# Vision block: convolutions, patch sorting, selective scan, attention, routed experts

A Trainium2 kernel in raw Bass, and a series of changes to it. Each change is traced through the code, then its result is given.

The kernel processes each image in phases: convolutions and a score-based ordering of patches, a selective scan over 8 chunks of 512 columns with 16 states, attention, and a mixture of experts. All phases share one SBUF arena of 44032 fp32 columns, cut into views by `k.at`, and eight PSUM banks reached through `k.bank`. Each phase is a block in which every engine runs its own instruction stream, ordered against the other engines by named semaphores from `k.sem`. In the scan, counters such as `sc_s` start with a credit, so that early waits on ring buffers pass without a special case. A phase ends with `clear`, an all-engine barrier that also resets the semaphores, except the `but` lowest-numbered ones.

## The inputs

The reference program's inputs, by name, type and shape:

~~~text
x: float32 [4, 128, 64, 64]
L0_conv_pe: float32 [4096, 128]
L0_conv_norm_g: float32 [128]
L0_conv_norm_b: float32 [128]
L0_conv_conv1_w: float32 [128, 1, 3, 3]
L0_conv_conv1_b: float32 [128]
L0_conv_ca1_w: float32 [32, 128]
L0_conv_ca2_w: float32 [128, 32]
L0_conv_conv2_w: float32 [128, 1, 3, 3]
L0_conv_conv2_b: float32 [128]
L0_conv_head_w: float32 [1, 128]
L0_conv_head_b: float32 [1]
L0_conv_in_proj_w: float32 [512, 128]
L0_conv_conv1d_w: float32 [256, 4]
L0_conv_conv1d_b: float32 [256]
L0_conv_x_proj_w: float32 [40, 256]
L0_conv_dt_proj_w: float32 [256, 8]
L0_conv_dt_proj_b: float32 [256]
L0_conv_A_log: float32 [256, 16]
L0_conv_D: float32 [256]
L0_conv_out_proj_w: float32 [128, 256]
L1_attn_W_qkv: float32 [128, 384]
L1_attn_W_out: float32 [128, 128]
L1_attn_b_out: float32 [128]
L1_ffn_router_w: float32 [128, 8]
L1_ffn_router_b: float32 [8]
L1_ffn_expert_w: float32 [8, 128, 128]
L1_ffn_expert_b: float32 [8, 128]
~~~

## The kernel

This version passes the check below. Parts that the changes do not touch are left out, as marked.

~~~python
import numpy as np
import concourse.bass as bass
from concourse import mybir
from contextlib import ExitStack
F32, BF16, F16, I32 = mybir.dt.float32, mybir.dt.bfloat16, mybir.dt.float16, mybir.dt.int32
ALU, ACT, AX = mybir.AluOpType, mybir.ActivationFunctionType, mybir.AxisListType
B, C, H, W = 4, 128, 64, 64
L = H * W
PS = 4
NP_ = (H // PS) * (W // PS)
TT = NP_ // 128
OFF = PS * PS
NT = TT * OFF
DI, DS, DR, DC = 2 * C, 16, C // 16, 4
HD = DI // 128
CH = 512
NCH = L // CH
PW = W + 2
HEADS, DH = 4, 32
SCALE = 10.0
NE = 8
SPLIT = 4096.0
SAFE = 60.0
ARENA = 44032
class Chain:
    def __init__(self, eng, sem):
        self.eng, self.sem, self.n = eng, sem, 0
    def __call__(self, ins):
        self.n += 1
        ins.then_inc(self.sem, 1)
        self.eng.wait_ge(self.sem, self.n)
class Kernel:
    def __init__(self, nc, ctx, ins, out, batches=B):
# ... lines 34 to 36 left out
        def sb(name, shape, dt=F32):
            return ctx.enter_context(nc.sbuf_tensor(name, shape, dt))
# ... lines 39 to 73 left out
        self.ps = ctx.enter_context(nc.psum_tensor("ps", [128, 8 * CH], F32))
    def sem(self, name):
        if name not in self.sems:
            self.sems[name] = self.ctx.enter_context(self.nc.semaphore(name))
        return self.sems[name]
    def clear(self, but=0):
        nums = sorted(s.num for s in self.sems.values())
        self.nc.all_engine_barrier(sems_to_clear=range(nums[but], nums[-1] + 1))
    def ready_table(self, act, func, n):
        if n > 1:
            act.wait_ge(self.sem("table_ready"), n - 1)
        act.activation(self.small[:, S_WARM:S_WARM + 1], self.ones[:, 0:1], func).then_inc(self.sem("table_ready"), 1)
    def load_x(self, sp, b, done):
        for i in range(4):
            sp.dma_start(self.at(X_AT + i * L // 4, L // 4), self.ins["x"][b, :, i * L // 4:(i + 1) * L // 4]).then_inc(done, 16)
        sp.wait_ge(done, 64)
    def bank(self, n, cols=CH, at=0):
        return self.ps[:, n * CH + at:n * CH + at + cols]
    def at(self, off, n):
        return self.R[:, off:off + n]
C_B1, C_B2, C_G, C_NB, C_HB, C_CB, C_DTB, C_D, C_ONE, C_BO = 0, 1, 2, 3, 4, 5, 7, 9, 11, 12
def patch_order(image, t, y):
    rows = H // TT
    v = image[:, t * rows * W:(t + 1) * rows * W].rearrange("p (h y w x) -> p y x h w", y=PS, w=W // PS, x=PS)
    return v[:, y]
def patch_tiles(tiles, t, y):
    n = PS * 128
    at = (t * PS + y) * n
    return tiles[:, at:at + n].rearrange("p (x h w) -> p x h w", x=PS, w=W // PS)
def setup(k):
# ... lines 104 to 106 left out
    def col(name, at):
        return (k.cols[:, at:at + 1], w[name].rearrange("(p a) -> p a", a=1))
# ... lines 109 to 137 left out
    with nc.Block() as block:
# ... lines 139 to 148 left out
        def _(pool):
# ... lines 150 to 164 left out
            for w in range(2):
                v = k.pick[:, w, :, 64 * w:64 * w + 64].rearrange("p h (g r) -> p h g r", g=2)
                step(pool.affine_select(out=v, in_=v, compare_op=ALU.not_equal, fill=1.0,
                                        base=0, pattern=[[-32, HEADS], [0, 2], [-1, 32]], channel_multiplier=1))
            step(pool.iota(k.iota[:, :], [[1, NP_]], base=0, channel_multiplier=0, allow_small_or_imprecise_dtypes=True))
            step(pool.iota(k.rank8[:, :], [[-1, NE]], base=NE, channel_multiplier=0, allow_small_or_imprecise_dtypes=True))
# ... lines 171 to 175 left out
            step(pool.affine_select(out=v, in_=v, compare_op=ALU.not_equal, fill=1.0,
                                    base=0, pattern=[[-32, NCH // 2], [-1, 2], [0, 32]], channel_multiplier=1))
            step(pool.memset(k.owin[:, :], 0.0))
            step(pool.memset(k.owin[:, 1:2], 1.0))
            step(pool.memset(k.ones[:, :], 1.0))
            step(pool.memset(k.cols[:, C_ONE:C_ONE + 1], 1.0))
        @block.vector
        def _(dve):
            for t in (k.hwin[:, :], k.xpw[:, :, :], k.dtw[:, :], k.expb[:, :, :], k.small[:, :], k.routw[:, :]):
                dve.memset(t, 0.0).then_inc(zeroed, 1)
# ... lines 186 to 192 left out
            for h in range(HD):
                step(act.mul(k.dmat[:, h, :], k.ident[:, :], k.cols[:, C_D + h:C_D + h + 1]))
    k.clear(but=1)
X_AT, PAD1_AT, PAD2_AT, FEAT_AT, SQ_AT, XT_AT, PE_AT, X1_AT, XP_AT, DIAG_AT = 39936, 4096, 8704, 13312, 17408, 21504, 25600, 29696, 33800, 37896
def score_and_sort(k, b):
    nc = k.nc
    x = k.at(X_AT, L)
    pad = [k.at(o, PW * PW).rearrange("p (h w) -> p h w", w=PW) for o in (PAD1_AT, PAD2_AT)]
    inner = [p[:, 1:H + 1, 1:W + 1] for p in pad]
    feat, sq, xp = k.at(FEAT_AT, L), k.at(SQ_AT, L), k.at(XP_AT, L)
    NG, PT, RG = 4, 4, H // 4
    S = k.small
    stats = S[:, 0:48].rearrange("p (n s) -> p n s", s=6)
    mv, g2, gm, rstd, t0, t1 = S[:, 48:50], S[:, 50:52], S[:, 52:53], S[:, 53:54], S[:, 54:55], S[:, 55:56]
    csum, ctot, hid, ca = S[:, 56:56 + NG], S[:, 64:65], S[0:C // 4, 65:66], S[:, 66:67]
    colv, rank = S[:, 68:70], S[:, 70:72]
    diag = k.at(DIAG_AT, 2 * PT * 128).rearrange("p (i t n) -> p i t n", i=2, t=PT)
    work = k.at(X1_AT, 4096)
    rows = [work[:, i * CH:(i + 1) * CH] for i in range(6)]
    bd = work[:, 3072:3072 + NP_].rearrange("p (n q) -> p n q", q=32)
    smb, junk = work[:, 3328:3328 + NP_], work[:, 3584:3584 + NP_]
    pe_in, stored = k.sem("pe_in"), k.sem("stored")
    border, gn_in, gn_sum, gn_var, gn_std, xn = (k.sem(n) for n in ("borders_zero", "gn_in", "gn_sum", "gn_var", "gn_std", "xn_ready"))
    conv, taps_s = k.sem("conv_mm"), k.sem("taps_added")
    gelu = [k.sem("gelu1_done"), k.sem("gelu2_done")]
    csm, hmm, hre, amm, ca_s, sums, sq_s = (k.sem(n) for n in ("csum_ready", "hid_mm", "hid_relu", "att_mm", "att_ready", "channel_sums", "squares"))
    head, sigs, pv, bd_s, bc, pm, pt = (k.sem(n) for n in ("head_mm", "sigmoids", "pv_ready", "scores_spread", "scores_bcast", "perm_ready", "permt_mm"))
    vch, diag_s = k.sem("v_chain"), k.sem("diag_ready")
    xt, pe_t = k.at(XT_AT, L), k.at(PE_AT, L)
    x1v = k.at(X1_AT, L).rearrange("p (s o) -> p o s", o=OFF)
    tr, xt_s, xtr, std, nrm, pmm = (k.sem(n) for n in ("tr_done", "tokens_stats", "var_ready", "std_ready", "norm_done", "perm_mm"))
    st = k.at(SQ_AT, NT * 6).rearrange("p (n s) -> p n s", s=6)
    tmv = k.at(SQ_AT + 192, NT * 2).rearrange("p (n s) -> p n s", s=2)
    rs = k.at(SQ_AT + 256, NT)
    token_bank = [4, 5, 0, 1, 2, 3, 4, 5]
    def tap(i, g, j):
        return pad[i][:, RG * g + j // 3:RG * g + j // 3 + RG, j % 3:j % 3 + W]
    def pair(i, g):
        return (NG * i + g) % 3
    def group(t, g):
        return t[:, g * RG * W:(g + 1) * RG * W].rearrange("p (h w) -> p h w", w=W)
    with nc.Block() as block:
        @block.sync
        def _(sp):
            pe_v = k.ins["pe"].rearrange("(t h y w x) c -> t y h w (x c)", t=TT, y=PS, w=W // PS, x=PS)
            dst = k.at(PE_AT, L).rearrange("p (t y n) -> p t y n", t=TT, y=PS)
            for t in range(TT):
                for y in range(PS):
                    for h in range(8):
                        sp.dma_start(dst[16 * h:16 * h + 16, t, y, :], pe_v[t, y, h]).then_inc(pe_in, 16)
            sp.wait_ge(pe_in, 16 * TT * PS * 8)
        @block.gpsimd
        def _(pool):
            for p in pad:
                pool.memset(p[:, 0:PW:PW - 1, :], 0.0).then_inc(border, 1)
                pool.memset(p[:, 1:H + 1, 0:PW:PW - 1], 0.0).then_inc(border, 1)
            pool.wait_ge(xn, 1)
            for t in range(TT):
                for y in range(PS):
                    pool.tensor_scalar(patch_tiles(xp, t, y), patch_order(x, t, y), gm, rstd, ALU.subtract, ALU.mult)\
                        .then_inc(k.sem("patches_ready"), 1)
        @block.vector
        def _(dve):
            step = Chain(dve, vch)
            for n in range(2):
                for t in range(PT):
                    dve.tensor_scalar(diag[:, n, t, :], k.ident[:, :], k.convw[:, n, t:t + 1], None, ALU.mult).then_inc(diag_s, 1)
            for n in range(NCH):
                step(dve.bn_stats(stats[:, n, :], x[:, n * CH:(n + 1) * CH]))
# ... lines 262 to 277 left out
            def taps(i, g):
                dve.wait_ge(conv, NG * i + g + 1)
                for j in range(PT, 9):
                    if j > PT:
                        dve.wait_ge(taps_s, (NG * i + g) * (9 - PT) + (j - PT))
                    ins = dve.scalar_tensor_tensor(group(feat, g), tap(i, g, j), k.convw[:, i, j:j + 1],
                                                   group(k.ps, pair(i, g)) if j == PT else group(feat, g), ALU.mult, ALU.add)
                    ins.then_inc(taps_s, 1)
            for g in range(NG):
                taps(0, g)
            dve.wait_ge(stored, 32)
            dve.wait_ge(sums, 2)
            step(dve.tensor_copy(rows[0], k.bank(6)))
            step(dve.scalar_tensor_tensor(rows[1], rows[0], -1.0 / C, rows[0], ALU.mult, ALU.mult))
            dve.tensor_tensor(rows[1], k.bank(7), rows[1], ALU.add).then_inc(pv, 1)
            taps(1, 0)
            dve.wait_ge(gelu[0], NG)
            step(dve.reduce_sum(ctot, csum, axis=AX.X))
            dve.tensor_scalar(ctot, ctot, 1.0 / L, None, ALU.mult).then_inc(csm, 1)
# ... lines 297 to 302 left out
            for g in range(NT // 4):
# ... lines 304 to 307 left out
                for i in range(4 * g, 4 * g + 4):
                    dve.bn_stats(st[:, i, :], xt[:, i * 128:(i + 1) * 128]).then_inc(xt_s, 1)
            dve.wait_ge(xt_s, NT)
            for i in range(NT):
                dve.bn_aggr(tmv[:, i, :], st[:, i, :]).then_inc(xt_s, 1)
            dve.wait_ge(xt_s, 2 * NT)
            dve.tensor_scalar(rs, tmv[:, :, 1], 1e-5, None, ALU.add).then_inc(xtr, 1)
            dve.wait_ge(sigs, 2)
            step(dve.tensor_scalar(rows[3], rows[3], 0.3, None, ALU.mult))
# ... lines 317 to 339 left out
        def _(act):
            act.wait_ge(gn_var, 1)
            act.activation(rstd, t0, ACT.Sqrt).then_inc(gn_std, 1)
            act.wait_ge(xn, 1)
            act.activation(sq.rearrange("p (h w) -> p h w", w=W), inner[0], ACT.Square).then_inc(sq_s, 1)
            act.wait_ge(border, 4)
            for g in range(NG):
                act.wait_ge(taps_s, (g + 1) * (9 - PT))
                act.activation(pad[1][:, 1 + RG * g:1 + RG * g + RG, 1:W + 1], group(feat, g), ACT.Gelu,
                               bias=k.cols[:, C_B1:C_B1 + 1], accum_out=csum[:, g:g + 1]).then_inc(gelu[0], 1)
            act.wait_ge(amm, 1)
            act.activation(ca, k.bank(7, 1), ACT.Sigmoid).then_inc(ca_s, 1)
            act.wait_ge(ca_s, 1)
            for g in range(NG):
                act.wait_ge(taps_s, (NG + g + 1) * (9 - PT))
                act.activation(group(feat, g), group(feat, g), ACT.Gelu, scale=ca, bias=k.cols[:, C_B2:C_B2 + 1]).then_inc(gelu[1], 1)
            act.wait_ge(head, 1)
            act.wait_ge(stored, 32)
            act.activation(rows[2], k.bank(6), ACT.Sigmoid, bias=k.cols[:, C_HB:C_HB + 1]).then_inc(sigs, 1)
            act.wait_ge(pv, 1)
            act.activation(rows[3], rows[1], ACT.Sigmoid, scale=10.0 / (C - 1)).then_inc(sigs, 1)
            act.wait_ge(xtr, 1)
            act.activation(rs, rs, ACT.Sqrt).then_inc(std, 1)
            for g in range(OFF // 2):
                act.wait_ge(pmm, g + 1)
# ... lines 365 to 367 left out
        def _(pe):
            pe.wait_ge(gn_in, 1)
            pe.matmul(k.bank(0, 2), k.group[:, :, :].rearrange("p a b -> p (a b)"), g2, start=True, stop=True).then_inc(gn_sum, 1)
            pe.wait_ge(diag_s, 2 * PT)
            pe.wait_ge(xn, 1)
            def taps(i, g):
                job = NG * i + g
                if i == 1:
                    pe.wait_ge(gelu[0], min(g + 2, NG))
                if job >= 3:
                    pe.wait_ge(taps_s, (job - 3) * (9 - PT) + 1)
                for n in range(2):
                    for j in range(PT):
                        last = pe.matmul(k.bank(pair(i, g) * 2 + n).rearrange("p (h w) -> p h w", w=W), diag[:, i, j, :],
                                         tap(i, g, j)[:, n * RG // 2:(n + 1) * RG // 2, :], start=j == 0, stop=j == PT - 1)
                last.then_inc(conv, 1)
            def over_channels(bank, window, rhs):
                for a in range(2):
                    for b in range(NCH // 2):
                        last = pe.matmul(bank[32 * b:32 * b + 32, :], window[:, 1 - a:33 - a], rhs(2 * b + a),
                                         start=a == 0, stop=a == 1, tile_position=(0, 32 * b))
                return last
            for g in range(NG):
                taps(0, g)
            over_channels(k.bank(6), k.owin, lambda n: pad[0][:, 1 + n * RG // 2:1 + (n + 1) * RG // 2, 1:W + 1]).then_inc(sums, 1)
            pe.wait_ge(sq_s, 1)
            over_channels(k.bank(7), k.owin, lambda n: sq[:, n * CH:(n + 1) * CH]).then_inc(sums, 1)
            taps(1, 0)
            taps(1, 1)
            pe.wait_ge(csm, 1)
            pe.wait_ge(pv, 1)
            pe.matmul(k.bank(6, 1)[0:C // 4, :], k.ca1[:, :], ctot, start=True, stop=True).then_inc(hmm, 1)
            taps(1, 2)
            pe.wait_ge(hre, 1)
            pe.matmul(k.bank(7, 1), k.ca2[:, :], hid, start=True, stop=True).then_inc(amm, 1)
            taps(1, 3)
            def token_tiles(g):
                if g < 6:
                    pe.wait_ge(taps_s, (2 * NG - 3 + g // 2) * (9 - PT) + 1)
                else:
                    pe.wait_ge(k.sem("tokens_embedded"), g - 5)
                pe.wait_ge(k.sem("patches_ready"), g + 1)
                for i in range(4):
                    at = g * CH + 128 * i
                    last = pe.transpose(k.bank(token_bank[g], 128, 128 * i), xp[:, at:at + 128], k.ident[:, :])
                last.then_inc(tr, 1)
            for g in range(6):
                token_tiles(g)
            pe.wait_ge(gelu[1], NG)
            over_channels(k.bank(6), k.hwin, lambda n: feat[:, n * CH:(n + 1) * CH]).then_inc(head, 1)
            token_tiles(6)
            token_tiles(7)
            pe.wait_ge(bd_s, 1)
            pe.matmul(k.bank(3, NP_), k.ones[:, :], bd.rearrange("p n q -> p (n q)"), start=True, stop=True).then_inc(bc, 1)
            for t in range(TT):
                pe.wait_ge(pm, t + 1)
                for u in range(TT):
                    last = pe.transpose(k.bank(7, 128, NP_ * u + 128 * t), k.perm[:, t, 128 * u:128 * u + 128], k.ident[:, :])
            last.then_inc(pt, 1)
            pe.wait_ge(nrm, NT)
            for o in range(0, OFF, 2):
                if o == OFF - 2:
                    pe.wait_ge(k.sem("permt_ready"), 1)
                for oo in (o, o + 1):
                    for t in range(TT):
                        last = pe.matmul(k.bank(o // 2, NP_, (oo % 2) * NP_), xt[:, (t * OFF + oo) * 128:(t * OFF + oo + 1) * 128],
# ... lines 434 to 436 left out
XC_AT, SZ_AT, DBC_AT, XI_AT = 0, 8192, 16384, 20480
STEPS_AT = 33792
def halves(t):
    return t.rearrange("p (h n) -> p h n", h=HD)
class Steps:
    def __init__(self, k, dt_banks):
        self.k, self.dt_banks = k, dt_banks
        at = [STEPS_AT]
        def take(cols):
            at[0] += cols
            return k.at(at[0] - cols, cols)
        self.dt, self.u = [take(HD * CH) for _ in range(2)], [take(HD * CH) for _ in range(2)]
        self.ab, self.onep, self.rx = take(HD * CH), take(HD * CH), take(HD * CH)
# ... lines 450 to 458 left out
    def credit_first(self, eng):
        for s, n in ((self.dt_mm, HD), (self.ab_s, 2), (self.e_s, 1), (self.w_s, 1), (self.q_s, 1), (self.ln_s, 1), (self.rx_s, 2),
                     (self.l1_s, 1), (self.dt_s, 2), (self.hi_s, 1), (self.mid_s, 1), (self.r_s, 1), (self.pc_s, 1)):
            eng.sem_inc(s, n)
    def tensor_dt(self, pe, c, h):
        k = self.k
        pe.matmul(k.bank(self.dt_banks[h]), k.dtw[:, h * 128:(h + 1) * 128], self.dbc[:, cols_of(c)], start=True, stop=True)\
            .then_inc(self.dt_mm, 1)
    def scalar_abs(self, act, c, h):
        k = self.k
        act.wait_ge(self.dt_mm, c * HD + (h + 1))
        bank, bias = k.bank(self.dt_banks[h]), k.cols[:, C_DTB + h:C_DTB + h + 1]
        act.activation(halves(self.ab)[:, h, :], bank, ACT.Abs, bias=bias).then_inc(self.ab_s, 1)
        act.activation(halves(self.rx)[:, h, :], bank, ACT.Relu, bias=bias).then_inc(self.rx_s, 1)
    def scalar_exp(self, act, c):
        act.wait_ge(self.ab_s, c * 2 + 2)
        act.activation(self.ab, self.ab, ACT.Exp, scale=-1.0).then_inc(self.e_s, 1)
    def scalar_one_plus(self, act, c):
        act.wait_ge(self.e_s, c + 1)
        act.wait_ge(self.pc_s, c + 1)
        act.activation(self.onep, self.ab, ACT.Identity, bias=self.k.cols[:, C_ONE:C_ONE + 1]).then_inc(self.w_s, 1)
    def scalar_log(self, act, c):
        act.wait_ge(self.q_s, c + 1)
        act.activation(self.onep, self.onep, ACT.Ln).then_inc(self.ln_s, 1)
    def scalar_high(self, act, c, q):
        act.activation(self.pieces[q][0:96, :], self.dbc[0:96, cols_of(c)], ACT.Copy).then_inc(self.hi_s, 1)
    def scalar_middle(self, act, c, q):
        act.wait_ge(self.r_s, c + 1)
        act.activation(self.pieces[q][0:64, :], self.rest[0:64, :], ACT.Copy).then_inc(self.mid_s, 1)
    def vector_rounding(self, dve, c):
        dve.wait_ge(self.w_s, c + 1)
        dve.scalar_tensor_tensor(self.ab, self.onep, 1.0, self.ab, ALU.subtract, ALU.subtract).then_inc(self.q_s, 1)
    def pool_wait(self, pool, sem, value):
        pool.wait_ge(sem, value)
        pool.sem_inc(self.k.sem("pool_waits_met"), 1)
    def pool_remainder(self, pool, c, q):
        self.pool_wait(pool, self.hi_s, c + 1)
        pool.tensor_tensor(self.rest[0:64, :], self.dbc[0:64, cols_of(c)], self.pieces[q][0:64, :], ALU.subtract).then_inc(self.r_s, 1)
    def pool_low(self, pool, c, q):
        self.pool_wait(pool, self.mid_s, c + 1)
        pool.tensor_tensor(self.pieces[q][0:32, :], self.rest[0:32, :], self.pieces[q][0:32, :], ALU.subtract).then_inc(self.pc_s, 1)
# ... lines 500 to 550 left out
            def keep_xi(c):
                for h in range(HD):
                    act.wait_ge(xi_mm, c * HD + (h + 1))
                    act.activation(xi[:, h, cols_of(c, CH, DC - 1)], k.bank(h), ACT.Copy).then_inc(xi_ev, 1)
            def silu_x(c):
                for h in range(HD):
                    act.wait_ge(tap_s, c * (HD * DC) + (HD * (DC - 1) + h + 1))
                    act.activation(xc[:, h, cols_of(c)], xc[:, h, cols_of(c)], ACT.Silu,
                                   bias=k.cols[:, C_CB + h:C_CB + h + 1]).then_inc(xc_s, 1)
            def silu_z(c):
                for h in range(HD):
                    act.wait_ge(z_mm, c * HD + (h + 1))
                    act.activation(sz[:, h, cols_of(c)], k.bank(2 + h), ACT.Silu).then_inc(z_ev, 1)
            def keep_dbc(c):
                act.wait_ge(xp_mm, c + 1)
                act.activation(dbc[:, cols_of(c)], k.bank(4), ACT.Copy).then_inc(xp_ev, 1)
            for s, n in ((xi_ev, HD), (z_ev, HD), (xp_ev, 1)):
                act.sem_inc(s, n)
            def body(c):
                keep_xi(c)
                silu_x(c - 1)
                silu_z(c)
                keep_dbc(c - 1)
# ... lines 574 to 624 left out
def cols_of(c, n=CH, at=0):
    return slice(c * n + at, (c + 1) * n + at) if isinstance(c, int) else bass.ds(c * n + at, n)
def scan(k):
    nc = k.nc
    B_BANK, C_BANK, DA_BANK, Y_BANK = 0, 1, 2, 6
# ... lines 630 to 639 left out
    def da(s, h):
        return k.bank(DA_BANK + HD * (s % 2) + h)
# ... lines 642 to 649 left out
    def first(c):
        return isinstance(c, int) and c == 0
    with nc.Block() as block:
        @block.tensor
        def _(pe):
            def total(c, s):
                pe.wait_ge(hc_s, c * DS + (s + 5))
                if s == 0:
                    pe.wait_ge(fin_s, c + 1)
# ... lines 659 to 663 left out
            def body(c, q, more):
                pe.wait_ge(pc_s, c + 1)
                for s in range(DS):
# ... lines 667 to 670 left out
                    if more and 1 <= s <= HD:
                        pe.wait_ge(rx_s, c * HD + (s + HD))
                    pe.matmul(k.bank(C_BANK), k.sel[:, DS + s, :], pieces[q], start=True, stop=True).then_inc(c_mm, 1)
                    if s >= 4:
                        total(c, s - 4)
# ... lines 676 to 684 left out
        def _(act):
            def body(c, q, more):
                act.wait_ge(dt_s, c * 2 + 1)
                for s in range(DS):
                    n = c * DS + s
                    for h in range(HD):
                        act.wait_ge(sc_s, c * (2 * DS) + (2 * s + h + 5))
                        act.activation(da(s, h), halves(dt[q])[:, h, :], ACT.Exp, scale=k.amat[:, h, s:s + 1]).then_inc(da_s, 1)
                    act.wait_ge(c_mm, n + 1)
# ... lines 694 to 709 left out
        def _(pool):
            def wait(sem, value):
                steps.pool_wait(pool, sem, value)
            def body(c, q, more):
                for s in range(DS):
                    wait(sc_s, c * (2 * DS) + (2 * s + 2 + 8))
                    pool.tensor_copy(k.hlast[:, s, :, :], halves(hb[s % 4])[:, :, CH - 1:CH]).then_inc(hl_s, 1)
                    wait(cs_s, c * DS + (s + 2))
                    wait(y_mm, c * DS + (s + 1))
                    pool.tensor_tensor(halves(g[s % 4]), halves(hb[s % 4]), cs[s % 4].unsqueeze(1).broadcast_to([128, HD, CH]),
                                       ALU.mult).then_inc(hc_s, 1)
                    if more and s == 0:
                        steps.pool_remainder(pool, c + 1, 1 - q)
                    if more and s == 5:
                        steps.pool_low(pool, c + 1, 1 - q)
                    if more and s in (10, 11, 12):
                        steps.pool_softplus(pool, c + 1, 1 - q, (10, 11, 12).index(s))
            pool.memset(k.hlast[:, :, :, :], 0.0).then_inc(k.sem("h_zero"), 1)
            pool.wait_ge(k.sem("h_zero"), 1)
            pool.sem_inc(hl_s, DS)
            pool.sem_inc(hc_s, 4)
            chunks(body, pool)
        @block.vector
        def _(dve):
            def inject(c, q, s):
                if s == 0:
                    dve.wait_ge(dt_s, c * 2 + 2)
                dve.wait_ge(b_mm, c * DS + (s + 1))
                dve.wait_ge(sc_s, c * (2 * DS) + (2 * s + 6))
                dve.tensor_tensor(halves(dbx[s % 2]), halves(u[q]), k.bank(B_BANK).unsqueeze(1).broadcast_to([128, HD, CH]),
                                  ALU.mult).then_inc(dbx_s, 1)
            def finish(c):
                dve.wait_ge(y_mm, c * DS + (DS + 4))
                dve.tensor_tensor(sz[:, :, cols_of(c)], k.bank(Y_BANK, 2 * CH).rearrange("p (h n) -> p h n", h=HD), sz[:, :, cols_of(c)],
                                  ALU.mult).then_inc(fin_s, 1)
            def body(c, q, more):
                inject(c, q, 0)
                for s in range(DS):
                    n = c * DS + s
                    dve.wait_ge(hl_s, n + (DS - 3))
                    dve.wait_ge(hc_s, n + 1)
                    dve.wait_ge(dbx_s, n + 2)
                    for h in range(HD):
                        dve.wait_ge(da_s, c * (2 * DS) + (2 * s + h + 1))
                        dve.tensor_tensor_scan(halves(hb[s % 4])[:, h, :], da(s, h), halves(dbx[s % 2])[:, h, :],
                                               k.hlast[:, s, h, :], ALU.mult, ALU.add).then_inc(sc_s, 1)
                        if h == 0 and s < DS - 1:
                            inject(c, q, s + 1)
                    if more and s == 8:
                        steps.vector_rounding(dve, c + 1)
                    if s == 2 and not first(c):
                        finish(c - 1)
            dve.sem_inc(dbx_s, 1)
            dve.sem_inc(cs_s, 1)
            dve.sem_inc(sc_s, 8)
            dve.sem_inc(fin_s, 1)
            dve.sem_inc(y_mm, 4)
            steps.credit_first(dve)
            chunks(body, dve)
            finish(NCH - 1)
    k.clear()
T_AT = 20480
def unsort(k, b):
    nc = k.nc
    y = k.at(SZ_AT, HD * L).rearrange("p (h n) -> p h n", h=HD)
    om, x, xp, t1 = k.at(DBC_AT, L), k.at(0, L), k.at(4096, L), k.at(T_AT, L)
    x_in, xp_s, o_mm, o_ev, t_mm = (k.sem(n) for n in ("x_in", "patches_ready", "outproj_mm", "outproj_read", "unsort_mm"))
    t_ev = k.sem("tokens_ready")
    with nc.Block() as block:
        @block.sync
        def _(sp):
            for i in range(4):
                sp.dma_start(x[:, i * 1024:(i + 1) * 1024], k.ins["x"][b, :, i * 1024:(i + 1) * 1024]).then_inc(x_in, 16)
        @block.gpsimd
        def _(pool):
            pool.wait_ge(x_in, 64)
            for t in range(TT):
                for r in range(PS):
                    pool.tensor_copy(patch_tiles(xp, t, r), patch_order(x, t, r)).then_inc(xp_s, 1)
# ... lines 789 to 810 left out
        def _(act):
            for g in range(0, NT // 4):
                act.wait_ge(o_mm, g + 1)
                act.activation(om[:, g * CH:(g + 1) * CH], k.bank(g), ACT.Copy).then_inc(o_ev, 1)
        @block.vector
        def _(dve):
            for g in range(NT // 4):
                dve.wait_ge(t_mm, g + 1)
                dve.tensor_copy(t1[:, g * CH:(g + 1) * CH], k.bank(g)).then_inc(t_ev, 1)
                dve.wait_ge(t_ev, g + 1)
                tile_stats(k, dve, g, TN_AT, T_AT)
    k.clear()
def tile_stats(k, dve, g, tn_at, x_at):
    x = k.at(x_at, L)
    st = k.at(tn_at, NT * 6).rearrange("p (n s) -> p n s", s=6)
    for i in range(4 * g, 4 * g + 4):
        dve.bn_stats(st[:, i, :], x[:, i * 128:(i + 1) * 128]).then_inc(k.sem("ln_stats"), 1)
def normalize(k, dve, act, tn_at, x_at, eps):
    x, tn = k.at(x_at, L), k.at(tn_at, L)
    S = k.small
# ... lines 831 to 834 left out
    if act is not None:
        act.wait_ge(var_s, 1)
        act.activation(rs, rs, ACT.Sqrt).then_inc(std_s, 1)
        return
    for i in range(NT):
        dve.bn_aggr(mv[:, i, :], st[:, i, :]).then_inc(st_s, 1)
    dve.wait_ge(st_s, NT)
    dve.tensor_scalar(rs, mv[:, :, 1], eps, None, ALU.add).then_inc(var_s, 1)
    dve.wait_ge(std_s, 1)
    dve.reciprocal(rs, rs).then_inc(st_s, 1)
    dve.wait_ge(st_s, NT + 1)
    for i in range(NT):
        dve.tensor_scalar(tn[:, i * 128:(i + 1) * 128], x[:, i * 128:(i + 1) * 128], mv[:, i, 0:1], rs[:, i:i + 1],
                          ALU.subtract, ALU.mult).then_inc(tn_s, 1)
TN_AT, TNT_AT = 24576, 28672
QF_AT, KF_AT, KH_AT, KL_AT, QH_AT, QL_AT = 0, 4096, 8192, 10240, 40960, 24576
QS_AT, KS_AT, V_AT, SUM_AT, RL_AT = 0, 32768, 16384, 26624, 43008
S_MV, S_SSQ, S_MAX, S_SC, S_U, S_PART, S_WARM = 0, 100, 102, 104, 106, 112, 149
def stack_heads(k, sp, to, high_at, low_at, high_groups, a, b, done):
    hi, lo = (k.at(at, L // 2).bitcast(F16) for at in (high_at, low_at))
    stack = k.at(to, 2 * L).bitcast(F16).rearrange("p (h n) -> p h n", h=HEADS)
    for g in range(4):
        src = hi if g in high_groups else lo
        for h in range(HEADS):
            sp.dma_start(stack[32 * g:32 * g + 32, h, a:b], src[32 * h:32 * h + 32, a:b]).then_inc(done, 16)
def qkv(k):
    nc = k.nc
    K_, Q_ = 0, 1
# ... lines 863 to 870 left out
    S = k.small
# ... lines 872 to 876 left out
    NG = NT // 4
    with nc.Block() as block:
        @block.tensor
        def _(pe):
# ... lines 881 to 885 left out
            for m in (K_, Q_):
                at = (1 - m) * C
                for c in range(NCH):
                    if m == K_:
                        pe.wait_ge(tr_ev, NG)
                    else:
                        pe.wait_ge(sq_s, c + 1)
                    pe.matmul(k.bank(c), k.wqkv[:, at:at + C], tnt[:, c * CH:(c + 1) * CH], start=True, stop=True).then_inc(mm, 1)
            for g in range(NG):
                pe.wait_ge(sq_s, NCH + g + 1)
                for i in range(4 * g, 4 * g + 4):
                    last = pe.matmul(k.ps[:, i * 128:(i + 1) * 128], tnt[:, i * 128:(i + 1) * 128], k.wqkv[:, 2 * C:3 * C], start=True, stop=True)
# ... lines 898 to 908 left out
        def _(act):
            def root(m):
                act.wait_ge(ss_s, m + 1)
                act.activation(sc[:, m:m + 1], ssq[:, m:m + 1], ACT.Sqrt).then_inc(root_s, 1)
            normalize(k, None, act, TN_AT, T_AT, 1e-5)
            for g in range(NG):
                act.wait_ge(tr, g + 1)
                act.activation(tnt[:, g * CH:(g + 1) * CH], k.bank(g), ACT.Copy).then_inc(tr_ev, 1)
            for m in (K_, Q_):
                for c in range(NCH):
                    act.wait_ge(mm, m * NCH + c + 1)
                    act.activation(full[m][:, c * CH:(c + 1) * CH], k.bank(c), ACT.Copy).then_inc(kept, 1)
                    act.activation(square[m][:, c * CH:(c + 1) * CH], k.bank(c), ACT.Square,
                                   accum_out=part[:, 0, m, c:c + 1]).then_inc(sq_s, 1)
                    if m == Q_ and c == 2:
                        root(K_)
            root(Q_)
            for g in range(NG):
                act.wait_ge(vmm, g + 1)
                act.activation(v[:, g * CH:(g + 1) * CH], k.bank(g), ACT.Copy).then_inc(vev, 1)
            act.wait_ge(split_s, 3)
            for h in range(HEADS):
                act.wait_ge(q0_mm, h + 1)
                act.activation(qstack[:, h, 0:CH], k.bank(h), ACT.Copy).then_inc(k.sem("q0_stacked"), 1)
        @block.vector
        def _(dve):
            normalize(k, dve, None, TN_AT, T_AT, 1e-5)
            step = Chain(dve, k.sem("v_chain"))
            def split(m, a, b):
                step(dve.tensor_scalar(hi[m][:, a:b], full[m][:, a:b], sc[:, m:m + 1], None, ALU.mult))
                dve.scalar_tensor_tensor(lo[m][:, a:b], full[m][:, a:b], sc[:, m:m + 1], hi[m][:, a:b], ALU.mult, ALU.subtract)\
                    .then_inc(split_s, 1)
            for m in (K_, Q_):
                for c in range(NCH):
                    dve.wait_ge(sq_s, m * NCH + c + 1)
                    dve.reduce_max(part[:, 1, m, c:c + 1], square[m][:, c * CH:(c + 1) * CH], axis=AX.X).then_inc(k.sem("maxima"), 1)
                dve.wait_ge(k.sem("maxima"), (m + 1) * NCH)
                dve.reduce_sum(ssq[:, m:m + 1], part[:, 0, m, :], axis=AX.X).then_inc(ss_s, 1)
                step(dve.reduce_max(mx[:, m:m + 1], part[:, 1, m, :], axis=AX.X))
                s, x = sc[:, m:m + 1], mx[:, m:m + 1]
                dve.wait_ge(root_s, m + 1)
                step(dve.tensor_scalar(s, s, 1e-12, None, ALU.max))
                step(dve.reciprocal(s, s))
                step(dve.scalar_tensor_tensor(x, x, s, s, ALU.mult, ALU.mult))
                step(dve.tensor_scalar(s, s, SPLIT, None, ALU.mult))
                dve.wait_ge(kept, (m + 1) * NCH)
                if m == K_:
                    split(m, 0, L)
                else:
                    split(m, 0, CH)
                    split(m, CH, L)
            dve.tensor_tensor(u, mx[:, 0:1], mx[:, 1:2], ALU.mult).then_inc(root_s, 1)
            dve.wait_ge(umm, 1)
            dve.tensor_scalar(k.flag[0:1, 0:1], k.bank(4, 1)[0:1, :], (SAFE / SCALE) ** 2 / C, None, ALU.is_gt).then_inc(k.sem("flag"), 1)
        @block.sync
        def _(sp):
            sp.wait_ge(split_s, 1)
            stack_heads(k, sp, KS_AT, KH_AT, KL_AT, (0, 2), 0, L, stacked)
            sp.wait_ge(stacked, 4 * HEADS * 16)
    k.clear()
def attend(k):
    qs, ks = (k.at(a, 2 * L).bitcast(F16).rearrange("p (h n) -> p h n", h=HEADS) for a in (QS_AT, KS_AT))
    v, ao = k.at(V_AT, L), k.at(TNT_AT, L)
    probs = [k.at(8192 + i * 2 * CH, 2 * CH) for i in range(8)]
    acc = [k.at(SUM_AT + i * 2 * CH, 2 * CH) for i in range(2)]
    rl = k.at(RL_AT, CH)
    NJ, NPAIR = L // 128, 2 * (L // 128)
    s_mm, exp_s, pv_s, acc_s, l_mm, l_s, norm_s = (k.sem(n) for n in (
        "scores_mm", "probs_ready", "pv_mm", "probs_summed", "sums_mm", "sums_inverse", "chunk_normed"))
    O, LS = 6, 7
    group = [p % 3 for p in range(NPAIR - 1)] + [1]
    direct = [j for j in range(NJ) if j % 6 == 5]
    NA = NPAIR - 2 * len(direct)
    def summed(c, p):
        before, p = (0, p + NPAIR) if p < 0 else (NA, p)
        return c * NA + (before + sum(i // 2 not in direct for i in range(p + 1)))
    def tensor(pe):
        def ones_by(t, start, stop):
            for h in range(HEADS):
                last = pe.matmul(k.ps[32 * h:32 * h + 32, LS * CH:(LS + 1) * CH], k.ones[:, 0:32],
                                 t[h // 2][:, (h % 2) * CH:(h % 2 + 1) * CH], start=start, stop=stop, tile_position=(0, 32 * h))
            return last
        def weigh(c, j):
            pe.wait_ge(exp_s, c * NPAIR + (2 * j + 2 + 3))
            if j == 0:
                pe.wait_ge(norm_s, c + 1)
            if j in direct:
                ones_by([probs[(2 * j + a) % 8] for a in range(2)], j == direct[0], False)
            for h in range(HEADS):
                last = pe.matmul(k.ps[32 * h:32 * h + 32, O * CH:(O + 1) * CH], v[:, j * 128 + 32 * h:j * 128 + 32 * h + 32],
                                 probs[(2 * j + h // 2) % 8][:, (h % 2) * CH:(h % 2 + 1) * CH],
                                 start=j == 0, stop=j == NJ - 1, tile_position=(0, 32 * h))
            last.then_inc(pv_s, 1)
        def finish(c):
            pe.wait_ge(acc_s, summed(c, NPAIR - 1))
            ones_by(acc, False, True).then_inc(l_mm, 1)
# ... lines 1005 to 1023 left out
        body(0, True)
        pe.wait_ge(k.sem("q_rest"), 4 * HEADS * 16)
        with pe.Fori(1, NCH) as c:
            body(c, False)
# ... lines 1028 to 1058 left out
def attend_guarded(k):
# ... lines 1060 to 1066 left out
    NJ, NPAIR, NR = L // 128, 2 * (L // 128), HEADS * CH // 128
# ... lines 1068 to 1070 left out
    O, LS = 6, 7
    def tensor(pe):
        def weigh(c, j):
# ... lines 1074 to 1078 left out
            last.then_inc(pv_s, 1)
        pe.wait_ge(k.sem("q_rest"), 4 * HEADS * 16)
        with pe.Fori(0, NCH) as c:
            pe.wait_ge(norm_s, c + 1)
            for r in range(NR):
# ... lines 1084 to 1088 left out
                last.then_inc(row_mm, 1)
                pe.wait_ge(diag_s, c * NR + (r + 1))
                pe.matmul(k.bank(0, 128), k.ones[:, :], diag, start=True, stop=True).then_inc(spread_mm, 1)
            pe.wait_ge(mb_s, c * NR + (NR + 1))
            for j in range(NJ):
                for a in range(2):
                    p = 2 * j + a
                    pe.wait_ge(shift_s, c * NPAIR + (p + 1 if p >= 3 else 3))
                    for e in range(2):
                        h = 2 * a + e
# ... lines 1099 to 1109 left out
    def scalar(act):
        with act.Fori(0, NCH) as c:
            for p in range(NPAIR):
                act.wait_ge(shift_s, c * NPAIR + (p + 1 + 3))
                act.activation(probs[p % 4], probs[p % 4], ACT.Exp, scale=SCALE / SPLIT ** 2).then_inc(exp_s, 1)
    def vector(dve):
# ... lines 1116 to 1119 left out
        with dve.Fori(0, NCH) as c:
            for r in range(NR):
# ... lines 1122 to 1124 left out
                dve.wait_ge(max_s, c * NR + (r + 1))
                dve.tensor_scalar(diag, k.ident[:, :], mcol, None, ALU.mult).then_inc(diag_s, 1)
                dve.wait_ge(spread_mm, c * NR + (r + 1))
                dve.tensor_copy(mb[:, h, 128 * i:128 * i + 128], k.bank(0, 128)).then_inc(mb_s, 1)
# ... lines 1129 to 1136 left out
            for p in range(NPAIR):
# ... lines 1138 to 1142 left out
                dve.tensor_tensor(probs[p % 4].rearrange("p (e n) -> p e n", e=2),
                                  k.bank(2 * (p % 3), 2 * CH).rearrange("p (e n) -> p e n", e=2),
                                  mb[:, 2 * a:2 * a + 2, :], ALU.subtract).then_inc(shift_s, 1)
                if p >= 1:
                    add(p - 1)
# ... lines 1148 to 1171 left out
        def _(act):
            for c in range(NCH):
                act.wait_ge(o_mm, c + 1)
                act.activation(ot[:, cols_of(c)], k.bank(c), ACT.Identity, bias=k.cols[:, C_BO:C_BO + 1]).then_inc(o_ev, 1)
        @block.vector
        def _(dve):
            for g in range(NT // 4):
                dve.wait_ge(t_mm, g + 1)
                dve.tensor_tensor(t1[:, g * CH:(g + 1) * CH], t1[:, g * CH:(g + 1) * CH], k.bank(g), ALU.add).then_inc(t_s, 1)
                dve.wait_ge(t_s, g + 1)
                tile_stats(k, dve, g, TN_AT, T_AT)
    k.clear()
def attention(k):
    guarded, bounded = attend_guarded(k), attend(k)
    with k.nc.Block() as block:
        @block.sync
        def _(sp):
            stack_heads(k, sp, QS_AT, QH_AT, QL_AT, (0, 1), CH, L, k.sem("q_rest"))
            sp.wait_ge(k.sem("q_rest"), 4 * HEADS * 16)
        @block.tensor
        def _(pe):
# ... lines 1193 to 1216 left out
def ffn(k, b):
# ... lines 1218 to 1232 left out
    NG = NT // 4
    def pair(i):
        return (i + 1) % 4
    def spread(col):
        return col.unsqueeze(2).broadcast_to([128, NT, NE])
    with nc.Block() as block:
# ... lines 1239 to 1256 left out
            def experts(i):
                for hb in range(2):
                    last = pe.matmul(k.bank(2 * pair(i) + hb), tnt[:, i * 128:(i + 1) * 128],
                                     k.expw[:, hb * 4:hb * 4 + 4, :].rearrange("p e c -> p (e c)"), start=True, stop=True)
                last.then_inc(emm, 1)
# ... lines 1262 to 1300 left out
            def halve(i, n):
                t = prod[i % 4]
                pool.tensor_tensor(t[:, 0:n, :], t[:, 0:n, :], t[:, n:2 * n, :], ALU.add).then_inc(hs, 1)
# ... lines 1304 to 1341 left out
            def finish(i):
                dve.wait_ge(hs, min(2 * i + 3, 2 * NT))
                t = prod[i % 4]
                tile = t1[:, i * 128:(i + 1) * 128]
                dve.tensor_tensor(tile, tile, t[:, 0, :], ALU.add).then_inc(ts, 1)
                dve.wait_ge(ts, 2 * i + 1)
                dve.tensor_tensor(tile, tile, t[:, 1, :], ALU.add).then_inc(ts, 1)
# ... lines 1349 to 1359 left out
        def _(sp):
            with sp.If(b < B - 1):
                k.load_x(sp, (b + 1) % B, k.sem("x_in"))
            sp.wait_ge(fe, NG // 2)
            sp.dma_start(k.out[b, :, 0:L // 2], img[:, 0:L // 2]).then_inc(out_s, 16)
            sp.wait_ge(fe, NG)
            sp.dma_start(k.out[b, :, L // 2:L], img[:, L // 2:L]).then_inc(out_s, 16)
    k.clear(but=1)
# ... lines 1368 to 1381 left out
            def _(sp):
                sp.wait_ge(k.sem("stored"), 32)
TRANSPOSED = {
# ... lines 1385 to 1387 left out
def kernel(**inputs):
# ... lines 1389 to 1396 left out
    ins = {n: nc.dram_tensor(n, a.shape, mybir.dt.from_np(a.dtype), kind="ExternalInput").ap() for n, a in arrays.items()}
    out = nc.dram_tensor("out", (B, C, L), F32, kind="ExternalOutput").ap()
# ... lines 1399 to 1402 left out
~~~

## The check

Each version is built for the chip and then run in the instruction-level simulator with its race detector on. The run must end, and the outputs must be finite and agree with the reference within bounds. A version can fail by a data race (a PSUM bank conflict among them), a semaphore race, a deadlock, NaN or inf, wrong values, a read of memory that it has not written, or a refusal by the build. The simulator fills memory that was never written with NaN and refuses most reads of bytes that still belong to an earlier tile.

## Change 1, to the kernel above

~~~diff
--- before.py
+++ after.py
@@ -217,13 +217,15 @@
     gelu = [k.sem("gelu1_done"), k.sem("gelu2_done")]
     csm, hmm, hre, amm, ca_s, sums, sq_s = (k.sem(n) for n in ("csum_ready", "hid_mm", "hid_relu", "att_mm", "att_ready", "channel_sums", "squares"))
     head, sigs, pv, bd_s, bc, pm, pt = (k.sem(n) for n in ("head_mm", "sigmoids", "pv_ready", "scores_spread", "scores_bcast", "perm_ready", "permt_mm"))
-    vch, diag_s = k.sem("v_chain"), k.sem("diag_ready")
+    vch, diag_s, lead, shift_s = k.sem("v_chain"), k.sem("diag_ready"), k.sem("lead_taps"), k.sem("shift_ready")
     xt, pe_t = k.at(XT_AT, L), k.at(PE_AT, L)
     x1v = k.at(X1_AT, L).rearrange("p (s o) -> p o s", o=OFF)
     tr, xt_s, xtr, std, nrm, pmm = (k.sem(n) for n in ("tr_done", "tokens_stats", "var_ready", "std_ready", "norm_done", "perm_mm"))
-    st = k.at(SQ_AT, NT * 6).rearrange("p (n s) -> p n s", s=6)
-    tmv = k.at(SQ_AT + 192, NT * 2).rearrange("p (n s) -> p n s", s=2)
-    rs = k.at(SQ_AT + 256, NT)
+    LN_AT = DIAG_AT + 2 * PT * 128
+    st = k.at(LN_AT, NT * 6).rearrange("p (n s) -> p n s", s=6)
+    tmv = k.at(LN_AT + 192, NT * 2).rearrange("p (n s) -> p n s", s=2)
+    rs, shift = k.at(LN_AT + 256, NT), k.at(LN_AT + 256 + NT, NT)
+    by_act = [i for i in range(NT) if i % 2]
     token_bank = [4, 5, 0, 1, 2, 3, 4, 5]
     def tap(i, g, j):
         return pad[i][:, RG * g + j // 3:RG * g + j // 3 + RG, j % 3:j % 3 + W]
~~~

The change moves the token statistics `st`, `tmv` and `rs` from `SQ_AT` to a new `LN_AT` just past `diag`, and adds a `shift` view, a `by_act` list and two semaphores. Two things are to be checked: whether the columns from `LN_AT` through `shift` overlap no buffer live in `score_and_sort`, and whether `lead_taps` and `shift_ready` fit the semaphore supply and the range `clear` resets.

`DIAG_AT` is 37896 and `diag` takes 2 * 4 * 128 = 1024 columns, so `LN_AT` is 38920. From there `st` takes 32 * 6 = 192 columns, `tmv` 64, `rs` 32 and `shift` 32, which ends at 39240. `x` begins at `X_AT` = 39936, `xp` ends at 37896, and `work`, `pe_t`, `xt`, `sq`, `feat` and both pads end at 33792 or below. The previous batch's output stores are covered too: `dve.wait_ge(stored, 32)` stands ahead of the first `bn_stats` into `st` on the same queue. The 320 columns therefore overlap no live buffer, and the statistics no longer share columns with `sq`.

`sem` takes one semaphore per new name, and the Trainium skill's architecture page gives 256 per core; the printed lines use fewer than 150 names. `clear` resets `range(nums[but], nums[-1] + 1)` over every entry of `self.sems`, which now holds both. The diff attaches no increment and no wait to `lead` or `shift_s`, so every existing count stays as it was.

Verdict: it passes the check.

Result: the version passed the check.

## Change 2, to the kernel above

~~~diff
--- before.py
+++ after.py
@@ -395,15 +395,18 @@
             taps(1, 0)
             taps(1, 1)
             pe.wait_ge(csm, 1)
-            pe.wait_ge(pv, 1)
             pe.matmul(k.bank(6, 1)[0:C // 4, :], k.ca1[:, :], ctot, start=True, stop=True).then_inc(hmm, 1)
             taps(1, 2)
             pe.wait_ge(hre, 1)
             pe.matmul(k.bank(7, 1), k.ca2[:, :], hid, start=True, stop=True).then_inc(amm, 1)
             taps(1, 3)
+            over_channels(k.bank(6), k.owin, lambda n: pad[0][:, 1 + n * RG // 2:1 + (n + 1) * RG // 2, 1:W + 1]).then_inc(sums, 1)
+            pe.wait_ge(sq_s, 1)
+            pe.wait_ge(ca_s, 1)
+            over_channels(k.bank(7), k.owin, lambda n: sq[:, n * CH:(n + 1) * CH]).then_inc(sums, 1)
             def token_tiles(g):
                 if g < 6:
-                    pe.wait_ge(taps_s, (2 * NG - 3 + g // 2) * (9 - PT) + 1)
+                    pe.wait_ge(taps_s, (2 * NG - 2 + g // 2) * (9 - PT))
                 else:
                     pe.wait_ge(k.sem("tokens_embedded"), g - 5)
                 pe.wait_ge(k.sem("patches_ready"), g + 1)
~~~

The change drops the tensor engine's `pv` wait before the `hmm` matmul, repeats both `over_channels` sums after `taps(1, 3)`, and raises the `taps_s` counts in `token_tiles`. Two things are to be checked: whether the vector engine's reads of banks 6 and 7 end before matmuls overwrite them, and whether the repeated sums find `pad[0]` and `sq` intact and both banks free.

The vector engine reads bank 6 in `step(dve.tensor_copy(rows[0], k.bank(6)))` and bank 7 in the `tensor_tensor` that increments `pv`. Both stand ahead of the `tensor_scalar` that increments `csm`. The Trainium skill's PSUM page calls this queue strict FIFO and ties increments to completion, so `pe.wait_ge(csm, 1)` puts both reads before the `hmm` and `amm` matmuls.

`dve.wait_ge(sums, 2)` is met by the first pair of sums, since matmuls complete in program order. Before the repeated bank 6 sum, `hre` shows `hid` made from bank 6, and before the repeated bank 7 sum, `ca_s` shows the Sigmoid done with bank 7. The Gelu writes `pad[1]`, leaving `pad[0]` whole. `st` overlays the start of `sq`, but its `bn_stats` need tokens in `xt`, whose transposes in `token_tiles` queue behind the repeated sums.

The new `taps_s` counts are 30, 35 and 40. Eight jobs of five taps give 40, the lines of each job wait only for `conv` and its own taps, and all eight `conv` groups are issued earlier, so every count is reached.

Verdict: it passes the check.

Result: the version passed the check.

## Change 3, to the kernel above

~~~diff
--- before.py
+++ after.py
@@ -735,7 +735,6 @@
                 if s == 0:
                     dve.wait_ge(dt_s, c * 2 + 2)
                 dve.wait_ge(b_mm, c * DS + (s + 1))
-                dve.wait_ge(sc_s, c * (2 * DS) + (2 * s + 6))
                 dve.tensor_tensor(halves(dbx[s % 2]), halves(u[q]), k.bank(B_BANK).unsqueeze(1).broadcast_to([128, HD, CH]),
                                   ALU.mult).then_inc(dbx_s, 1)
             def finish(c):
@@ -754,6 +753,7 @@
                         dve.tensor_tensor_scan(halves(hb[s % 4])[:, h, :], da(s, h), halves(dbx[s % 2])[:, h, :],
                                                k.hlast[:, s, h, :], ALU.mult, ALU.add).then_inc(sc_s, 1)
                         if h == 0 and s < DS - 1:
+                            dve.wait_ge(sc_s, c * (2 * DS) + (2 * s + 8))
                             inject(c, q, s + 1)
                     if more and s == 8:
                         steps.vector_rounding(dve, c + 1)
~~~

The change takes the `sc_s` wait out of `inject` and puts one in `body`, before the call that injects step `s + 1`. Two things are to be checked: whether `inject(c, q, 0)` writes `dbx[0]` only after the previous chunk's scans have read it, and whether the count `2 * s + 8` covers the scans that last read `dbx[(s + 1) % 2]`.

`inject(c, q, 0)` writes both halves of `dbx[0]`, last read by the step 14 scans of the chunk before, which are its scans 29 and 30. What it waits for now is `dt_s` and `b_mm`, which announce `u` and the B matmul. The earlier waits in the queue stop short: at step 15 the wait on `dbx_s` for `n + 2` covers the injection of step 15, queued between scans 29 and 30, and `da_s` rests on ScalarE's `sc_s` wait, 36 less the credit of 8, or 28 scans. No printed wait orders the second scan of step 14 before the write.

In `body`, `2 * s + 8` less 8 is `2 * s` scans of the chunk, all of steps 0 to `s - 1`. Step `s - 1` last read `dbx[(s + 1) % 2]`, so that place holds.

At the start of chunk 1 the write to `dbx[0]` is therefore unordered against a read. The two step 15 scans stand between them in the queue, but queue order without a wait does not satisfy the detector, so the version races.

Verdict: it fails with a data race.

Result: the version failed with a data race.

~~~text
RaceCondition: Single-core race (core 0)
WRITE(arena) without proper synchronization with prior op READ(arena) which is DVE instruction #315, but this WRITE is only synchronized with DVE instructions through #314.
Prior Instruction I-4544 : DVE TensorScalarPtr wait:S[da_ready]>=30 out=[dt.float32@arena_set+25088:[[44032, 128], [1, 512]]] in=[dt.float32@ps_set+1536:[[4096, 128], [1, 512]], dt.float32@hlast_set+29:[[32, 128], [1, 1]], dt.float32@arena_set+20992:[[44032, 128], [1, 512]]] op0=AluOpType.mult reverse0=False op1=AluOpType.add reverse1=False apply_transpose=False is_tensor_scalar_addr=False is_scalar_tensor_tensor=True is_tensor_tensor_scan=True negate_second_output=False  update:S[scan_done]++1
[cut]
~~~
